# A change to a kernel

A Trainium2 kernel in Tile for eight cores. Each change is traced through the code before it is run; then its result is given, and at the end why.

## The inputs

From the reference program:

~~~python
kernel_name = 'mk_adaln_d1_jaxref_r8_b2a806'
~~~

The reference program's inputs, by name, type and shape, before any split over the cores:

~~~text
L0_attn_hidden_states: bfloat16 [2, 512, 512]
L0_attn_Wq: bfloat16 [512, 4096]
L0_attn_bq: bfloat16 [4096]
L0_attn_Wk: bfloat16 [512, 1024]
L0_attn_bk: bfloat16 [1024]
L0_attn_Wv: bfloat16 [512, 1024]
L0_attn_bv: bfloat16 [1024]
L0_attn_Wo: bfloat16 [4096, 512]
L0_attn_bo: bfloat16 [512]
L0_ffn_gate_w: bfloat16 [8, 512]
L0_ffn_base_w: bfloat16 [512, 512]
L0_ffn_base_b: bfloat16 [512]
L0_ffn_lora_A: bfloat16 [8, 16, 512]
L0_ffn_lora_B: bfloat16 [8, 512, 16]
L0_c: bfloat16 [2, 512]
L0_wmod: bfloat16 [512, 3072]
~~~

## The kernel

This version passes the check below.

~~~python
import contextlib
import numpy as np
import ml_dtypes
import concourse.bass as bass
import concourse.tile as tile
from concourse import mybir
from concourse.libnrt import (
    PhysicalAddress,
    get_dma_mask_from_physical,
    logical_to_physical_core_id,
)
BF = mybir.dt.bfloat16
F32 = mybir.dt.float32
ACTF = mybir.ActivationFunctionType
ALU = mybir.AluOpType
AX = mybir.AxisListType
ENG = mybir.EngineType
EPS = 1e-5
NH = 8
QS = 128.0 ** -0.5
BIG = 3.0e38
def input_shard_spec():
    hd = ("core_b", "hbm")
    return {
        "L0_attn_hidden_states": ("core_a", None, None),
        "L0_c": ("core_a", None),
        "L0_attn_Wq": (None, hd),
        "L0_attn_bq": (hd,),
        "L0_attn_Wk": (None, hd),
        "L0_attn_bk": (hd,),
        "L0_attn_Wv": (None, hd),
        "L0_attn_bv": (hd,),
        "L0_attn_Wo": (hd, None),
    }
def _tables():
    half = 64
    inv = 1.0 / 10000.0 ** (np.arange(half, dtype=np.float32) / half)
    ang = np.arange(512, dtype=np.float32)[None, :] * inv[:, None].astype(np.float32)
    c, s = np.cos(ang), np.sin(ang)
    bf = ml_dtypes.bfloat16
    ident = np.eye(128, dtype=np.float32)
    mask = np.where(np.arange(128)[None, :] <= np.arange(128)[:, None], 0.0, 1e30)
    cs = np.concatenate([np.concatenate([c, c]), np.concatenate([s, -s])], axis=1)
    mk = np.concatenate([np.zeros((128, 384)), mask], axis=1)
    return ident.astype(bf), cs.astype(bf), mk.astype(bf)
def kernel(tc, ins, outs):
    nc = tc.nc
    x, out = ins["L0_attn_hidden_states"], outs[0]
    ident_np, cs_np, mask_np = _tables()
    ident_d = nc.inline_tensor(ident_np, name="ident_d")
    cs_d = nc.inline_tensor(cs_np, name="cs_d")
    mask_d = nc.inline_tensor(mask_np, name="mask_d")
    with contextlib.ExitStack() as st:
        cst = st.enter_context(tc.sbuf_pool(name="cst", bufs=1))
        wk = st.enter_context(tc.sbuf_pool(name="wk", bufs=3))
        pw = st.enter_context(tc.sbuf_pool(name="pw", bufs=4))
        sm = st.enter_context(tc.sbuf_pool(name="sm", bufs=4))
        pss = st.enter_context(tc.psum_pool(name="pss", bufs=3))
        pst = st.enter_context(tc.psum_pool(name="pst", bufs=2))
        psa = st.enter_context(tc.psum_pool(name="psa", bufs=1))
        cpb = psa.tile([128, 512], F32, name="cpb")
        acc = [psa.tile([128, 2, 256], F32, name=f"acc{n}") for n in range(2)]
        def tp_half():
            return pst.tile([128, 512], BF, name="tp")
        pid = nc.sync.partition_id()
        xt = cst.tile([128, 4, 512], BF, name="xt")
        xi = x[0].rearrange("(i p) d -> p i d", p=128)
        c_rows = cst.tile([4, 128], BF, name="c_rows")
        ident = cst.tile([128, 128], BF, name="ident")
        wm1 = cst.tile([128, 4, 1024], BF, name="wm1")
        cs = cst.tile([128, 1024], BF, name="cs")
        maskt = cst.tile([128, 512], BF, name="maskt")
        wkt = cst.tile([128, 4, 256], BF, name="wkt")
        wqt = cst.tile([128, 4, 1024], BF, name="wqt")
        wvt = cst.tile([128, 4, 256], BF, name="wvt")
        b_rows = cst.tile([20, 128], BF, name="b_rows")
        wmod_v = ins["L0_wmod"].rearrange("(k p) n -> p k n", p=128)
        wq_v = ins["L0_attn_Wq"].rearrange("(k p) n -> p k n", p=128)
        nc.sync.dma_start(out=xt[:, 0, :], in_=xi[:, 0])
        nc.scalar.dma_start(out=c_rows[:], in_=ins["L0_c"][0].rearrange("(k p) -> k p", p=128))
        nc.scalar.dma_start(out=ident[:], in_=ident_d[:, :])
        nc.sync.dma_start(out=xt[:, 1, :], in_=xi[:, 1])
        nc.sync.dma_start(out=xt[:, 2:4, :], in_=xi[:, 2:4])
        nc.scalar.dma_start(out=wm1[:, :, 0:512], in_=wmod_v[:, :, 0:512])
        nc.sync.dma_start(out=wm1[:, :, 512:1024], in_=wmod_v[:, :, 512:1024])
        nc.sync.dma_start(out=wkt[:], in_=ins["L0_attn_Wk"].rearrange("(k p) n -> p k n", p=128))
        nc.sync.dma_start(out=wqt[:, :, 0:256], in_=wq_v[:, :, 0:256])
        nc.sync.dma_start(out=cs[:], in_=cs_d[:, :])
        nc.sync.dma_start(out=wvt[:], in_=ins["L0_attn_Wv"].rearrange("(k p) n -> p k n", p=128))
        for name, lo, n in (("L0_attn_bq", 0, 8), ("L0_attn_bk", 8, 2), ("L0_attn_bv", 10, 2),
                            ("L0_attn_bo", 12, 4), ("L0_ffn_base_b", 16, 4)):
            nc.gpsimd.dma_start(out=b_rows[lo:lo + n, :], in_=ins[name].rearrange("(k p) -> k p", p=128))
        nc.gpsimd.dma_start(out=maskt[:], in_=mask_d[:, :])
        nc.sync.dma_start(out=wqt[:, :, 256:1024], in_=wq_v[:, :, 256:1024])
        wot = cst.tile([128, 8, 512], BF, name="wot")
        nc.sync.dma_start(out=wot[:], in_=ins["L0_attn_Wo"].rearrange("(h p) n -> p h n", p=128))
        wm2 = cst.tile([128, 4, 2048], BF, name="wm2")
        nc.sync.dma_start(out=wm2[:], in_=wmod_v[:, :, 1024:3072])
        bw = cst.tile([128, 4, 512], BF, name="bw")
        nc.sync.dma_start(out=bw[:], in_=ins["L0_ffn_base_w"].rearrange("(o p) d -> p o d", p=128))
        la = cst.tile([128, 512], BF, name="la")
        nc.sync.dma_start(out=la[:], in_=ins["L0_ffn_lora_A"].rearrange("e r d -> (e r) d"))
        gw = cst.tile([8, 512], BF, name="gw")
        nc.sync.dma_start(out=gw[:], in_=ins["L0_ffn_gate_w"][:, :])
        lb = cst.tile([128, 4, 8, 16], BF, name="lb")
        for o in range(4):
            nc.sync.dma_start(out=lb[:, o], in_=ins["L0_ffn_lora_B"].rearrange("e (o p) r -> p o e r", p=128)[:, o])
        xo = cst.tile([128, 512], BF, name="xo")
        for g in range(2):
            nc.sync.dma_start(out=xo[g * 64:(g + 1) * 64, :],
                              in_=x[0, bass.ds((pid % 4) * 64 + (256 if g == 0 else 0), 64), :])
        C, S = cs[:, 0:512], cs[:, 512:1024]
        epst = cst.tile([128, 1], F32, name="epst")
        nc.vector.memset(epst[:], EPS)
        oneb = cst.tile([128, 128], BF, name="oneb")
        nc.vector.memset(oneb[:], 1.0 / 512.0)
        nc.scalar.preload_act_table_set("natural_log_exp_and_others")
        tx = [cst.tile([128, 4, 4, 64], BF, name=f"tx{g}") for g in range(2)]
        rx = [cst.tile([128, 4, 4, 64], BF, name=f"rx{g}") for g in range(2)]
        ysend = [cst.tile([64, 512], BF, name=f"ysend{g}") for g in range(2)]
        yall = [cst.tile([64, 8, 512], BF, name=f"yall{g}") for g in range(2)]
        ms = tc.manual_schedule()
        ms.__enter__()
        mv = cst.tile([128, 4, 2], F32, name="mv")
        rs = cst.tile([128, 4], F32, name="rs")
        silT = cst.tile([128, 4], BF, name="silT")
        xn = cst.tile([128, 4, 512], BF, name="xn")
        hT = cst.tile([128, 4, 512], BF, name="hT")
        def stats(i):
            stt = sm.tile([128, 6], F32, name="stt")
            nc.vector.bn_stats(stt[:], xt[:, i, :])
            nc.vector.bn_aggr(mv[:, i, :], stt[:])
        def rstd(i):
            nc.scalar.activation(rs[:, i:i + 2], mv[:, i:i + 2, 1], ACTF.Ln, bias=epst[:])
            nc.scalar.activation(rs[:, i:i + 2], rs[:, i:i + 2], ACTF.Exp, scale=-0.5)
        def norm(i):
            nc.vector.tensor_scalar(xn[:, i, :], xt[:, i, :], mv[:, i, 0:1], rs[:, i:i + 1],
                                    ALU.subtract, ALU.mult)
        def warm(n):
            for _ in range(n):
                nc.tensor.matmul(cpb[:, 0:128], lhsT=oneb[:], rhs=oneb[:], start=True, stop=True)
        hps = [pss.tile([128, 2, 512], BF, name="ps") for _ in range(2)]
        def xtrans(i):
            for k in range(4):
                nc.tensor.transpose(hps[k // 2][:, k % 2, i * 128:(i + 1) * 128],
                                    xn[:, i, k * 128:(k + 1) * 128], ident[:])
        warm(30)
        cT = tp_half()
        nc.tensor.transpose(cT[:, 0:4], c_rows[:], ident[0:4, 0:4])
        warm(16)
        e_c = sm.tile([128, 4], F32, name="e_c")
        nmr = cst.tile([128, 1], F32, name="nmr")
        nc.scalar.activation(e_c[:], cT[:, 0:4], ACTF.Exp, scale=-1.0)
        stats(0)
        stats(1)
        rstd(0)
        stats(2)
        stats(3)
        rstd(2)
        nc.vector.tensor_scalar_add(e_c[:], e_c[:], 1.0)
        nc.vector.reciprocal(e_c[:], e_c[:])
        nc.vector.tensor_tensor(silT[:], cT[:, 0:4], e_c[:], ALU.mult)
        norm(0)
        nc.vector.scalar_tensor_tensor(nmr[:], mv[:, 2, 0:1], -1.0, rs[:, 2:3], ALU.mult, ALU.mult)
        nc.scalar.activation(xn[:, 2, :], xt[:, 2, :], ACTF.Identity, bias=nmr[:], scale=rs[:, 2:3])
        norm(1)
        norm(3)
        warm(12)
        xtrans(0)
        xtrans(1)
        mod_ps = pss.tile([128, 8], F32, name="ps")
        for j in range(8):
            for k in range(4):
                nc.tensor.matmul(mod_ps[:, j:j + 1], lhsT=wm1[:, k, j * 128:(j + 1) * 128],
                                 rhs=silT[:, k:k + 1], start=(k == 0), stop=(k == 3))
        xtrans(3)
        xtrans(2)
        sa = cst.tile([128, 4], F32, name="sa")
        ca1 = cst.tile([128, 4], F32, name="ca1")
        nc.vector.tensor_copy(sa[:], mod_ps[:, 0:4])
        nc.vector.tensor_scalar_add(ca1[:], mod_ps[:, 4:8], 1.0)
        for k in range(4):
            tp = hps[k // 2][:, k % 2, :]
            if k < 2:
                nc.vector.tensor_scalar(hT[:, k, :], tp, ca1[:, k:k + 1], sa[:, k:k + 1], ALU.mult, ALU.add)
            else:
                nc.scalar.activation(hT[:, k, :], tp, ACTF.Identity, bias=sa[:, k:k + 1], scale=ca1[:, k:k + 1])
        bp = tp_half()
        nc.tensor.transpose(bp[:, 0:20], b_rows[:], ident[0:20, 0:20])
        bT = cst.tile([128, 20], F32, name="bT")
        nc.vector.tensor_copy(bT[:], bp[:, 0:20])
        bqs = cst.tile([128, 8], F32, name="bqs")
        nc.vector.tensor_scalar_mul(bqs[:], bT[:, 0:8], -QS)
        ms.__exit__(None, None, None)
        region = []
        def manual(*engines):
            if region:
                region.pop().__exit__(None, None, None)
            if engines:
                region.append(tc.manual_schedule(engines=set(engines)))
                region[0].__enter__()
        manual(ENG.PE, ENG.Pool)
        kr = cst.tile([128, 2, 512], BF, name="kr")
        qr = cst.tile([128, NH, 512], BF, name="qr")
        vt = cst.tile([128, 4, 2, 129], BF, name="vt")
        nc.gpsimd.memset(vt[:, :, :, 128:129], 1.0)
        def rope(dst, ps, bias, scale, fast):
            qb = wk.tile([128, 512], BF, name="qb")
            t1 = wk.tile([128, 512], BF, name="t1")
            t2 = wk.tile([128, 512], BF, name="t2")
            e = nc.vector if fast else nc.gpsimd
            def first():
                nc.scalar.activation(qb[:], ps, ACTF.Identity, bias=bias, scale=scale)
                e.tensor_tensor(t1[:], qb[:], C, ALU.mult)
            def second():
                nc.vector.tensor_tensor(t2[0:64, :], qb[64:128, :], S[64:128, :], ALU.mult)
                nc.vector.tensor_tensor(t2[64:128, :], qb[0:64, :], S[0:64, :], ALU.mult)
                e.tensor_tensor(dst, t1[:], t2[:], ALU.add)
            return [first, second]
        def proj(wt, col):
            ps = pss.tile([128, 512], F32, name="ps")
            for k in (0, 2, 1, 3):
                nc.tensor.matmul(ps[:], lhsT=wt[:, k, col:col + 128], rhs=hT[:, k, :],
                                 start=(k == 0), stop=(k == 3))
            return ps
        def proj_k(g, fast=False):
            ps = proj(wkt, g * 128)
            return rope(kr[:, g, :], ps[:], bT[:, 8 + g:9 + g], 1.0, fast)
        def proj_q(h, fast=False):
            ps = proj(wqt, h * 128)
            return rope(qr[:, h, :], ps[:], bqs[:, h:h + 1], -QS, fast)
        def proj_v(i2):
            ps = pss.tile([128, 512], F32, name="ps")
            for i in (2 * i2, 2 * i2 + 1):
                for k in range(4):
                    nc.tensor.matmul(ps[:, (i % 2) * 256:(i % 2 + 1) * 256],
                                     lhsT=hT[:, k, i * 128:(i + 1) * 128], rhs=wvt[:, k, :],
                                     start=(k == 0), stop=(k == 3))
            nc.scalar.copy(vt[:, 2 * i2:2 * i2 + 2, :, 0:128], ps[:].rearrange("p (i g n) -> p i g n", i=2, g=2))
        mdx = cst.tile([128, 16], F32, name="mdx")
        gb2 = cst.tile([128, 4], F32, name="gb2")
        gabo = cst.tile([128, 4], F32, name="gabo")
        gbb = cst.tile([128, 4], F32, name="gbb")
        bwT = cst.tile([128, 4, 512], BF, name="bwT")
        laT = cst.tile([128, 4, 128], BF, name="laT")
        gwT = cst.tile([128, 4, 8], BF, name="gwT")
        lbT = cst.tile([128, 512], BF, name="lbT")
        xr = cst.tile([128, 4, 128], F32, name="xr")
        xc = cst.tile([128, 4, 128], F32, name="xc")
        mp = cpb[:, 272:288]
        def mod2_mm(part):
            for j in range(part * 4, part * 4 + 4):
                for k in range(4):
                    nc.tensor.matmul(mp[:, j:j + 1], lhsT=wm2[:, k, j * 128:(j + 1) * 128],
                                     rhs=silT[:, k:k + 1], start=(k == 0), stop=(k == 3))
        def mod2():
            sg = sm.tile([128, 16], F32, name="sg")
            ab = sm.tile([128, 16], F32, name="ab")
            nc.vector.tensor_scalar(sg[:], mp, 0.0, 0.5, ALU.is_ge, ALU.subtract)
            nc.vector.tensor_scalar_mul(ab[:], mp, -1.0)
            nc.vector.tensor_tensor(ab[:], ab[:], mp, ALU.max)
            nc.vector.tensor_scalar(ab[:], ab[:], 0.25, 2.0, ALU.max, ALU.mult)
            nc.vector.tensor_tensor(mdx[:], ab[:], sg[:], ALU.mult)
            nc.vector.tensor_copy(mdx[:, 4:8], mp[:, 4:8])
            nc.vector.tensor_scalar_add(mdx[:, 8:12], mp[:, 8:12], 1.0)
            nc.vector.tensor_scalar_mul(gb2[:], mdx[:, 12:16], 2.0)
            nc.vector.tensor_tensor(gabo[:], mdx[:, 0:4], bT[:, 12:16], ALU.mult)
            nc.vector.tensor_tensor(gbb[:], mdx[:, 12:16], bT[:, 16:20], ALU.mult)
        def gb_fold(o):
            nc.vector.tensor_scalar_mul(bw[:, o, :], bw[:, o, :], mdx[:, 12 + o:13 + o])
            lbo = lb[:, o].rearrange("p e r -> p (e r)")
            nc.vector.tensor_scalar_mul(lbo, lbo, gb2[:, o:o + 1])
        later = []
        def const_tp():
            return pss.tile([128, 512], BF, name="ps")
        def const_bw(k):
            tp = const_tp()
            for o in range(4):
                nc.tensor.transpose(tp[:, o * 128:(o + 1) * 128], bw[:, o, k * 128:(k + 1) * 128], ident[:])
            later.append(lambda: nc.vector.tensor_copy(bwT[:, k, :], tp[:]))
        def const_lora():
            tp = pss.tile([128, 544], BF, name="ps")
            for k in range(4):
                nc.tensor.transpose(tp[:, k * 128:(k + 1) * 128], la[:, k * 128:(k + 1) * 128], ident[:])
                nc.tensor.transpose(tp[:, 512 + k * 8:520 + k * 8], gw[:, k * 128:(k + 1) * 128], ident[0:8, 0:8])
            def rest():
                nc.vector.tensor_copy(laT[:].rearrange("p k e -> p (k e)"), tp[:, 0:512])
                nc.vector.tensor_copy(gwT[:].rearrange("p k e -> p (k e)"), tp[:, 512:544])
            later.append(rest)
        def const_lb():
            tp = const_tp()
            for o in range(4):
                nc.tensor.transpose(tp[:, o * 128:(o + 1) * 128], lb[:, o].rearrange("p e r -> p (e r)"), ident[:])
            later.append(lambda: nc.vector.tensor_copy(lbT[:], tp[:]))
        def const_x():
            tp = const_tp()
            for k in range(4):
                nc.tensor.transpose(tp[:, k * 128:(k + 1) * 128], xo[:, k * 128:(k + 1) * 128], ident[:])
            def bc(col):
                return col[:].rearrange("p (k o) -> p k o", o=1).broadcast_to([128, 4, 128])
            def rest():
                nc.vector.tensor_tensor(xr[:], tp[:].rearrange("p (k t) -> p k t", k=4), bc(gabo), ALU.add)
                nc.gpsimd.tensor_tensor(xc[:], xr[:], bc(gbb), ALU.add)
            later.append(rest)
        class Unit:
            def __init__(self, h, tiles, grp):
                self.h, self.tiles, self.grp = h, tiles, grp
            def scores(self):
                h, g = self.h, self.h // 4
                n = len(self.tiles)
                self.off = [0] * n
                for a in range(1, n):
                    self.off[a] = self.off[a - 1] + (self.tiles[a - 1] + 1) * 128
                self.tot = self.off[-1] + (self.tiles[-1] + 1) * 128
                self.nm = sm.tile([128, 2], F32, name="nm")
                self.pr = pw.tile([128, 512], BF, name="pr")
                self.sp = pss.tile([128, 512], F32, name="ps")
                for a, i in enumerate(self.tiles):
                    L = (i + 1) * 128
                    nc.tensor.matmul(self.sp[:, self.off[a]:self.off[a] + L],
                                     lhsT=qr[:, h, i * 128:(i + 1) * 128], rhs=kr[:, g, 0:L],
                                     start=True, stop=True)
            def softmax(self):
                for a, i in enumerate(self.tiles):
                    L = (i + 1) * 128
                    s = self.sp[:, self.off[a]:self.off[a] + L]
                    nc.vector.tensor_tensor_reduce(s, s, maskt[:, 512 - L:512], 1.0, BIG, ALU.add, ALU.min,
                                                   self.nm[:, a:a + 1])
                for a, i in enumerate(self.tiles):
                    L = (i + 1) * 128
                    o = self.off[a]
                    nc.scalar.activation(self.pr[:, o:o + L], self.sp[:, o:o + L], ACTF.Exp, scale=-1.0,
                                         bias=self.nm[:, a:a + 1])
            def transp_mm(self):
                self.tp = pst.tile([128, 512], BF, name="tp")
                self.pt = pw.tile([128, 512], BF, name="pt")
                for j in range(self.tot // 128):
                    nc.tensor.transpose(self.tp[:, j * 128:(j + 1) * 128], self.pr[:, j * 128:(j + 1) * 128], ident[:])
            def transp_evac(self):
                nc.vector.tensor_copy(self.pt[:, 0:self.tot], self.tp[:, 0:self.tot])
            def pv(self):
                h, g = self.h, self.h // 4
                for a, i in enumerate(self.tiles):
                    cp = cpb[:, (i % 2) * 129:(i % 2 + 1) * 129]
                    for j in range(i + 1):
                        p0 = self.off[a] + j * 128
                        nc.tensor.matmul(cp, lhsT=self.pt[:, p0:p0 + 128], rhs=vt[:, j, g, :],
                                         start=(j == 0), stop=(j == i))
        ctx, cn = {}, {}
        def ctx_evac(u):
            c = wk.tile([128, 256], BF, name="cn")
            rl = sm.tile([128, 2], F32, name="rl")
            nc.vector.reciprocal(rl[:], cpb[:, 0:258].rearrange("p (i n) -> p i n", i=2)[:, :, 128])
            for i in range(2):
                nc.scalar.mul(c[:, i * 128:(i + 1) * 128], cpb[:, i * 129:i * 129 + 128], rl[:, i:i + 1])
            cn[u.h] = c
        def ctx_transp(u):
            g = u.h // 4
            tp = pst.tile([128, 512], BF, name="tp")
            for o in (0, 128):
                nc.tensor.transpose(tp[:, o:o + 128], cn[u.h][:, o:o + 128], ident[:])
            c = wk.tile([128, 256], BF, name="ctx")
            if u.grp:
                nc.vector.tensor_scalar_add(c[:], tp[:, 0:256], bT[:, 10 + g:11 + g])
            else:
                nc.scalar.activation(c[:], tp[:, 0:256], ACTF.Identity, bias=bT[:, 10 + g:11 + g])
            ctx[u.h] = c
        def wo(h):
            for n in range(4):
                nc.tensor.matmul(acc[n // 2][:, n % 2, :], lhsT=wot[:, h, n * 128:(n + 1) * 128], rhs=ctx[h][:],
                                 start=(h == 0 and n % 2 == 0), stop=(h == NH - 1 and n % 2 == 1))
        def acc_evac(g):
            for n in range(4):
                src = acc[n // 2][:, n % 2, :].rearrange("p (j t) -> p j t", j=4)
                if n < 2:
                    nc.scalar.activation(tx[g][:, :, n, :], src, ACTF.Copy, scale=mdx[:, n:n + 1])
                else:
                    nc.vector.tensor_scalar_mul(tx[g][:, :, n, :], src, mdx[:, n:n + 1])
        with tc.collective(replica_groups=[list(range(8))], sems=4,
                           shared_outs=[r[:] for r in rx] + [y[:] for y in yall]) as cc:
            def arms():
                for arm in tc.SwitchCoreId([ENG.Pool]):
                    chip = arm.logical - arm.logical % 8
                    yield arm, arm.logical % 8, [
                        logical_to_physical_core_id(chip + r, arm.node_id_4) for r in range(8)]
            def dst_of(arm, phys, ap, sem):
                pa = PhysicalAddress.from_phys(phys, node_id=arm.node_id_4)
                return bass.Dst(ap, rid=pa.rid, pnc=pa.pnc, write_sem=sem.sem)
            def exchange(g):
                for arm, me, phys in arms():
                    b, s = me // 4, me % 4
                    cc.remote_dma_fused([
                        bass.RemoteDMATransfer(
                            dma_engine_mask=0xF << (4 * (s ^ j)), src=tx[g][:, j],
                            dst=dst_of(arm, phys[4 * b + j], rx[g][:, s], cc.sems[g]))
                        for j in range(4)])
                cc.wait_inc(cc.sems[g], 16, acquire=[rx[g][:]])
            def send_y(g):
                for arm, me, phys in arms():
                    if me:
                        cc.remote_dma_fused([bass.RemoteDMATransfer(
                            dma_engine_mask=get_dma_mask_from_physical(phys[me], phys[0]), src=ysend[g][:],
                            dst=dst_of(arm, phys[0], yall[g][:, me], cc.sems[2 + g]))])
            def wait_y(g):
                for arm, me, phys in arms():
                    if not me:
                        cc.wait_inc(cc.sems[2 + g], sum(
                            get_dma_mask_from_physical(phys[r], phys[0]).bit_count() for r in range(1, 8)),
                            acquire=[yall[g][:]])
            def chain(g):
                tok = slice(g * 64, (g + 1) * 64)
                xp = pst.tile([128, 4, 64], F32, name="tp")
                for s in range(4):
                    nc.tensor.matmul(xp[:].rearrange("p k t -> p (k t)"), lhsT=ident[:],
                                     rhs=rx[g][:, s].rearrange("p k t -> p (k t)"), start=(s == 0), stop=(s == 3))
                x1 = sm.tile([128, 4, 64], BF, name="x1")
                nc.vector.tensor_tensor(x1[:], xp[:], xr[:, :, tok], ALU.add)
                sq = sm.tile([128, 4, 64], BF, name="sq")
                nc.vector.tensor_tensor(sq[:], x1[:], x1[:], ALU.mult)
                x1c = sm.tile([128, 4, 64], BF, name="x1c")
                yield
                stp = pst.tile([128, 2, 64], F32, name="tp")
                for k in range(4):
                    nc.tensor.matmul(stp[:, 0, :], lhsT=oneb[:], rhs=x1[:, k, :], start=(k == 0), stop=(k == 3))
                for k in range(4):
                    nc.tensor.matmul(stp[:, 1, :], lhsT=oneb[:], rhs=sq[:, k, :], start=(k == 0), stop=(k == 3))
                var = sm.tile([128, 64], F32, name="var")
                nc.scalar.activation(var[:], stp[:, 0, :], ACTF.Square)
                nc.vector.tensor_tensor(x1c[:], xp[:], xc[:, :, tok], ALU.add)
                nc.vector.tensor_tensor(var[:], stp[:, 1, :], var[:], ALU.subtract)
                nc.scalar.activation(var[:], var[:], ACTF.Ln, bias=epst[:])
                nc.scalar.activation(var[:], var[:], ACTF.Exp, scale=-0.5)
                u = sm.tile([128, 4, 64], F32, name="u")
                nc.vector.tensor_tensor(u[:], x1[:], stp[:, 0:1, :].broadcast_to([128, 4, 64]), ALU.subtract)
                nc.vector.tensor_tensor(u[:], u[:], var[:].rearrange("p (o t) -> p o t", o=1)
                                        .broadcast_to([128, 4, 64]), ALU.mult)
                h2 = sm.tile([128, 4, 64], BF, name="h2")
                for k in range(4):
                    if k % 2 == 0:
                        nc.vector.tensor_scalar(h2[:, k, :], u[:, k, :], mdx[:, 8 + k:9 + k], mdx[:, 4 + k:5 + k],
                                                ALU.mult, ALU.add)
                    else:
                        nc.scalar.activation(h2[:, k, :], u[:, k, :], ACTF.Identity, bias=mdx[:, 4 + k:5 + k],
                                             scale=mdx[:, 8 + k:9 + k])
                yield
                gp = pss.tile([128, 128], F32, name="ps")
                lgp, lowp = gp[0:64, 0:8], gp[:, 64:128]
                for k in range(4):
                    nc.tensor.matmul(lgp, lhsT=h2[:, k, :], rhs=gwT[:, k, :], start=(k == 0), stop=(k == 3))
                for k in range(4):
                    nc.tensor.matmul(lowp, lhsT=laT[:, k, :], rhs=h2[:, k, :], start=(k == 0), stop=(k == 3))
                def base():
                    yp = pss.tile([64, 512], F32, name="ps")
                    for k in range(4):
                        nc.tensor.matmul(yp[:], lhsT=h2[:, k, :], rhs=bwT[:, k, :], start=(k == 0), stop=False)
                    for k in range(4):
                        nc.tensor.matmul(yp[:, k * 128:(k + 1) * 128], lhsT=x1c[:, k, :], rhs=ident[:],
                                         start=False, stop=False)
                    return yp
                if g:
                    yp = base()
                m8 = sm.tile([64, 8], F32, name="m8")
                nc.vector.max(m8[:], lgp)
                nm1 = sm.tile([64, 1], F32, name="nm1")
                nc.vector.tensor_scalar_mul(nm1[:], m8[:, 0:1], -1.0)
                ex = sm.tile([64, 8], F32, name="ex")
                nc.scalar.activation(ex[:], lgp, ACTF.Exp, bias=nm1[:])
                low = sm.tile([128, 64], F32, name="low")
                nc.scalar.copy(low[:], lowp)
                wg = sm.tile([64, 8], F32, name="wg")
                ws = sm.tile([64, 1], F32, name="ws")
                nc.vector.scalar_tensor_tensor(wg[:], lgp, m8[:, 1:2], ex[:], ALU.is_ge, ALU.mult, accum_out=ws[:])
                nc.vector.reciprocal(ws[:], ws[:])
                wx = sm.tile([64, 8, 16], BF, name="wx")
                nc.vector.tensor_scalar_mul(wx[:], wg[:].rearrange("p (e o) -> p e o", o=1)
                                            .broadcast_to([64, 8, 16]), ws[:])
                yield
                tp = tp_half()
                nc.tensor.transpose(tp[:, 0:64], wx[:].rearrange("p e r -> p (e r)"), ident[0:64, 0:64])
                lw = sm.tile([128, 64], BF, name="lw")
                nc.vector.tensor_tensor(lw[:], tp[:, 0:64], low[:], ALU.mult)
                yield
                if not g:
                    yp = base()
                nc.tensor.matmul(yp[:], lhsT=lw[:], rhs=lbT[:], start=False, stop=True)
                nc.scalar.copy(ysend[g][:], yp[:])
                send_y(g)
            adds = []
            def flush():
                for f in list(adds):
                    f.pop(0)()
                    if not f:
                        adds.remove(f)
            adds.append(proj_k(0, True))
            flush()
            adds.append(proj_q(0, True))
            flush()
            adds.append(proj_k(1))
            flush()
            proj_v(0)
            adds.append(proj_q(1, True))
            flush()
            proj_v(1)
            adds.append(proj_q(2))
            flush()
            manual(ENG.PE, ENG.Pool, ENG.DVE, ENG.Activation)
            ua = [Unit(h, [i], 0) for h in range(NH) for i in (3, 2)]
            ub = [Unit(h, [1, 0], 1) for h in range(NH)]
            units = ua + ub
            NU = len(units)
            units[0].scores()
            chA = None
            for t in range(NU):
                if t == 2 * NH:
                    manual(ENG.PE, ENG.Pool)
                if t + 1 < NU:
                    units[t + 1].scores()
                if 2 <= t:
                    units[t - 2].transp_mm()
                if 3 <= t:
                    units[t - 3].pv()
                if 8 <= t < 12:
                    gb_fold(t - 8)
                if t == 10:
                    const_x()
                if t == 11:
                    const_lora()
                if 12 <= t < 16:
                    const_bw(t - 12)
                if t == 16:
                    const_lb()
                units[t].softmax()
                if 3 <= t and units[t - 3].tiles[0] != 3:
                    ctx_evac(units[t - 3])
                if 2 <= t:
                    units[t - 2].transp_evac()
                flush()
                if 4 <= t and units[t - 4].tiles[0] != 3:
                    ctx_transp(units[t - 4])
                while later:
                    later.pop(0)()
                if 6 <= t:
                    u = units[t - 6]
                    if u.tiles[0] != 3:
                        wo(u.h)
                        if u.h == NH - 1 and u.grp == 0:
                            acc_evac(0)
                            exchange(0)
                if t % 2 == 0 and t // 2 + 3 < NH:
                    adds.append(proj_q(t // 2 + 3))
                if 3 <= t < 7:
                    mod2_mm(t - 3)
                if t == 6:
                    later.append(mod2)
            ch = [chain(0), chain(1)]
            u = units[-6:]
            def tr(x):
                x.transp_mm()
                x.transp_evac()
            def pv(x):
                x.pv()
                ctx_evac(x)
            tr(u[4])
            pv(u[3])
            ctx_transp(u[2])
            wo(u[0].h)
            tr(u[5])
            wo(u[1].h)
            pv(u[4])
            ctx_transp(u[3])
            wo(u[2].h)
            pv(u[5])
            ctx_transp(u[4])
            wo(u[3].h)
            next(ch[0])
            ctx_transp(u[5])
            wo(u[4].h)
            next(ch[0])
            wo(u[5].h)
            acc_evac(1)
            exchange(1)
            next(ch[0])
            next(ch[1])
            next(ch[0])
            next(ch[1])
            next(ch[0], None)
            wait_y(0)
            for _ in ch[1]:
                pass
            wait_y(1)
        manual()
        ov = out.rearrange("b (g s p) d -> g p b s d", g=2, p=64)
        for arm in tc.SwitchCoreId([ENG.SP, ENG.Activation]):
            if arm.logical % 8 == 0:
                for g in range(2):
                    o = ov[1 - g]
                    nc.sync.dma_start(out=o[:, 0, 0], in_=ysend[g][:])
                    (nc.scalar if g else nc.sync).dma_start(out=o[:, 0, 1:4], in_=yall[g][:, 1:4])
                    nc.sync.dma_start(out=o[:, 1], in_=yall[g][:, 4:8])
~~~

## The check

Each version is built for the chip and then run in the instruction-level simulator with its race detector on. The run must end, and the outputs must be finite and agree with the reference within bounds. A version can fail by a data race, a semaphore race, a deadlock, NaN or inf, wrong values, a read of memory that it has not written, or a refusal by the build. The simulator fills memory that was never written with NaN and refuses most reads of bytes that still belong to an earlier tile. Tile gives a tile its slot at its first write; tiles of one tag take their slots in the order in which the code first writes them, while other ready work may be reordered; a deadlock over slots is found when the kernel is built.

## Change 1, to the kernel above

~~~diff
--- before.py
+++ after.py
@@ -284,8 +284,8 @@
                 nc.tensor.transpose(tp[:, k * 128:(k + 1) * 128], la[:, k * 128:(k + 1) * 128], ident[:])
                 nc.tensor.transpose(tp[:, 512 + k * 8:520 + k * 8], gw[:, k * 128:(k + 1) * 128], ident[0:8, 0:8])
             def rest():
-                nc.vector.tensor_copy(laT[:].rearrange("p k e -> p (k e)"), tp[:, 0:512])
-                nc.vector.tensor_copy(gwT[:].rearrange("p k e -> p (k e)"), tp[:, 512:544])
+                nc.scalar.copy(laT[:].rearrange("p k e -> p (k e)"), tp[:, 0:512])
+                nc.scalar.copy(gwT[:].rearrange("p k e -> p (k e)"), tp[:, 512:544])
             later.append(rest)
         def const_lb():
             tp = const_tp()
@@ -299,7 +299,9 @@
             def bc(col):
                 return col[:].rearrange("p (k o) -> p k o", o=1).broadcast_to([128, 4, 128])
             def rest():
-                nc.vector.tensor_tensor(xr[:], tp[:].rearrange("p (k t) -> p k t", k=4), bc(gabo), ALU.add)
+                for k in range(4):
+                    nc.scalar.activation(xr[:, k, :], tp[:, k * 128:(k + 1) * 128], ACTF.Identity,
+                                         bias=gabo[:, k:k + 1])
                 nc.gpsimd.tensor_tensor(xc[:], xr[:], bc(gbb), ALU.add)
             later.append(rest)
         class Unit:
@@ -376,7 +378,7 @@
                     nc.scalar.activation(tx[g][:, :, n, :], src, ACTF.Copy, scale=mdx[:, n:n + 1])
                 else:
                     nc.vector.tensor_scalar_mul(tx[g][:, :, n, :], src, mdx[:, n:n + 1])
-        with tc.collective(replica_groups=[list(range(8))], sems=4,
+        with tc.collective(replica_groups=[list(range(8))], sems=5,
                            shared_outs=[r[:] for r in rx] + [y[:] for y in yall]) as cc:
             def arms():
                 for arm in tc.SwitchCoreId([ENG.Pool]):
@@ -395,18 +397,20 @@
                             dst=dst_of(arm, phys[4 * b + j], rx[g][:, s], cc.sems[g]))
                         for j in range(4)])
                 cc.wait_inc(cc.sems[g], 16, acquire=[rx[g][:]])
+            def y_sem(g, me):
+                return cc.sems[2 + g + (me >= 4 and g)]
             def send_y(g):
                 for arm, me, phys in arms():
                     if me:
                         cc.remote_dma_fused([bass.RemoteDMATransfer(
                             dma_engine_mask=get_dma_mask_from_physical(phys[me], phys[0]), src=ysend[g][:],
-                            dst=dst_of(arm, phys[0], yall[g][:, me], cc.sems[2 + g]))])
-            def wait_y(g):
+                            dst=dst_of(arm, phys[0], yall[g][:, me], y_sem(g, me)))])
+            def wait_y(g, ranks=range(1, 8)):
                 for arm, me, phys in arms():
                     if not me:
-                        cc.wait_inc(cc.sems[2 + g], sum(
-                            get_dma_mask_from_physical(phys[r], phys[0]).bit_count() for r in range(1, 8)),
-                            acquire=[yall[g][:]])
+                        cc.wait_inc(y_sem(g, ranks[0]), sum(
+                            get_dma_mask_from_physical(phys[r], phys[0]).bit_count() for r in ranks),
+                            acquire=[yall[g][:, ranks[0]:ranks[-1] + 1]])
             def chain(g):
                 tok = slice(g * 64, (g + 1) * 64)
                 xp = pst.tile([128, 4, 64], F32, name="tp")
@@ -510,25 +514,24 @@
             NU = len(units)
             units[0].scores()
             chA = None
-            for t in range(NU):
-                if t == 2 * NH:
-                    manual(ENG.PE, ENG.Pool)
-                if t + 1 < NU:
-                    units[t + 1].scores()
+            def consts(t):
+                if 7 <= t < 11:
+                    gb_fold(t - 7)
+                if t == 10:
+                    const_lora()
+                if 11 <= t < 15:
+                    const_bw(t - 11)
+                if t == 15:
+                    const_lb()
+                if t == 16:
+                    const_x()
+            def first_loop(t):
+                units[t + 1].scores()
                 if 2 <= t:
                     units[t - 2].transp_mm()
                 if 3 <= t:
                     units[t - 3].pv()
-                if 8 <= t < 12:
-                    gb_fold(t - 8)
-                if t == 10:
-                    const_x()
-                if t == 11:
-                    const_lora()
-                if 12 <= t < 16:
-                    const_bw(t - 12)
-                if t == 16:
-                    const_lb()
+                consts(t)
                 units[t].softmax()
                 if 3 <= t and units[t - 3].tiles[0] != 3:
                     ctx_evac(units[t - 3])
@@ -539,55 +542,85 @@
                     ctx_transp(units[t - 4])
                 while later:
                     later.pop(0)()
-                if 6 <= t:
-                    u = units[t - 6]
-                    if u.tiles[0] != 3:
-                        wo(u.h)
-                        if u.h == NH - 1 and u.grp == 0:
-                            acc_evac(0)
-                            exchange(0)
+                if 6 <= t and units[t - 6].tiles[0] != 3:
+                    wo(units[t - 6].h)
                 if t % 2 == 0 and t // 2 + 3 < NH:
                     adds.append(proj_q(t // 2 + 3))
                 if 3 <= t < 7:
                     mod2_mm(t - 3)
                 if t == 6:
                     later.append(mod2)
+            def second_loop(t):
+                if t + 1 < NU:
+                    units[t + 1].scores()
+                units[t - 2].transp_mm()
+                old = units[t - 3].grp == 0
+                if old:
+                    units[t - 3].pv()
+                consts(t)
+                if t >= 20:
+                    ctx_evac(units[t - 4])
+                units[t].softmax()
+                if old and units[t - 3].tiles[0] != 3:
+                    ctx_evac(units[t - 3])
+                units[t - 2].transp_evac()
+                while later:
+                    later.pop(0)()
+                c = units[t - 5] if t >= 21 else units[t - 4]
+                if t != 20 and c.tiles[0] != 3:
+                    ctx_transp(c)
+                u = units[t - 6]
+                if u.tiles[0] != 3:
+                    wo(u.h)
+                    if u.h == NH - 1 and u.grp == 0:
+                        acc_evac(0)
+                        exchange(0)
+                if not old:
+                    units[t - 3].pv()
+            for t in range(2 * NH):
+                first_loop(t)
+            for t in range(2 * NH, NU):
+                second_loop(t)
+            manual(ENG.PE, ENG.Pool)
             ch = [chain(0), chain(1)]
-            u = units[-6:]
+            u = units
             def tr(x):
                 x.transp_mm()
                 x.transp_evac()
-            def pv(x):
-                x.pv()
-                ctx_evac(x)
-            tr(u[4])
-            pv(u[3])
-            ctx_transp(u[2])
-            wo(u[0].h)
-            tr(u[5])
-            wo(u[1].h)
-            pv(u[4])
-            ctx_transp(u[3])
-            wo(u[2].h)
-            pv(u[5])
-            ctx_transp(u[4])
-            wo(u[3].h)
+            tr(u[22])
+            ctx_evac(u[20])
+            ctx_transp(u[19])
+            wo(u[18].h)
+            u[21].pv()
+            tr(u[23])
+            ctx_transp(u[20])
+            wo(u[19].h)
+            ctx_evac(u[21])
+            u[22].pv()
             next(ch[0])
-            ctx_transp(u[5])
-            wo(u[4].h)
+            ctx_transp(u[21])
+            wo(u[20].h)
+            ctx_evac(u[22])
+            u[23].pv()
             next(ch[0])
-            wo(u[5].h)
+            ctx_transp(u[22])
+            wo(u[21].h)
+            ctx_evac(u[23])
+            wo(u[22].h)
+            next(ch[0])
+            ctx_transp(u[23])
+            wo(u[23].h)
             acc_evac(1)
             exchange(1)
             next(ch[0])
+            next(ch[0], None)
             next(ch[1])
-            next(ch[0])
             next(ch[1])
-            next(ch[0], None)
             wait_y(0)
             for _ in ch[1]:
                 pass
-            wait_y(1)
+            wait_y(1, range(1, 4))
+            wait_y(1, range(4, 8))
         manual()
         ov = out.rearrange("b (g s p) d -> g p b s d", g=2, p=64)
         for arm in tc.SwitchCoreId([ENG.SP, ENG.Activation]):
~~~

### Trace

1. Hunks in order.
- `const_lora.rest`: two evacuations of a `ps` tile move from DVE to ScalarE, into `laT` and `gwT`.
- `const_x.rest`: one DVE add becomes four ScalarE `Identity` activations with bias `gabo[:, k:k + 1]`, writing `xr`.
- `tc.collective`: `sems` goes from 4 to 5.
- `y_sem`, `send_y`, `wait_y`: the semaphore index is now chosen from g and me; `wait_y` takes a rank range and acquires a slice of `yall[g]`.
- Constant work moves into `consts(t)`: `gb_fold` at t=7..10, `const_lora` at 10, `const_bw` at 11..14, `const_lb` at 15, `const_x` at 16.
- The loop splits into `first_loop` (t=0..15) and `second_loop` (t=16..23). `manual(ENG.PE, ENG.Pool)` moves after both. In the second loop, `pv` goes to the end of the trip and `ctx_evac` to the next trip.
- The tail is rewritten over `u = units`, with the chain steps reordered.

2. The two rest hunks. ScalarE may read PSUM in any dtype at element alignment, and it writes SBUF here (the Trainium skill, PSUM page). `tp[:, k * 128:(k + 1) * 128]` is 128 bf16 columns, matching `xr[:, k, :]`. `gabo[:, k:k + 1]` is a [128,1] fp32 bias, as the existing `bias=bT[...]` is. The old add gave tp plus gabo broadcast over tokens; the new form gives the same. `gabo` is written in `mod2`, whose trip is settled in step 5; `const_x` is at t=16. Legal.

3. Semaphores. `2 + g + (me >= 4 and g)`: for g=0 it is 2 for every me. For g=1 it is 3 with me 1..3 (False adds 0) and 4 with me 4..7. The largest index, 4, fits `sems=5`. `wait_y(0)` uses ranks 1..7 on semaphore 2 and sums all seven masks. `wait_y(1, range(1, 4))` uses `y_sem(1, 1)` = 3 and sums ranks 1..3; `range(4, 8)` uses semaphore 4 and ranks 4..7. Each wait counts exactly the senders of its semaphore. The acquired slices are [1:4], [4:8] and, for g=0, [1:8], which cover what the output DMAs read.

4. The second loop's indices by hand. `units[0..15]` are group 0, odd indices holding tile 2; `units[16..23]` are group 1.
- pv: t=16,17,18 run units 13,14,15 with `old` true; evacuations of 13 and 15 follow at 16 and 18. At t=19, `units[16].pv()` ends the trip. t=20 evacuates 16, then runs pv 17; t=23 evacuates 19, then runs pv 20. The tail evacuates 20, runs pv 21, evacuates 21, runs pv 22, evacuates 22, runs pv 23 and evacuates 23. Every `cpb` result is read before the next unit's pv in program order.
- ctx_transp: 13 at t=17, 15 at t=19, none at 20, 16 to 18 at t=21..23, 19 to 23 in the tail; each follows its evacuation.
- wo: 11 at 17, 13 at 19, 15 at 21 with `acc_evac(0)` and `exchange(0)`, then 16 at 22, which starts the second accumulation with `start=True` after the evacuation. Unit 17 is at 23, and 18..23 are in the tail.
- Transposes: units 14..21 in the loop, 22 and 23 by `tr`. All units are covered once.

5. `consts(t)` is called in `first_loop` ahead of `units[t].softmax()` and ahead of `while later: later.pop(0)()`. Is `mod2` done before the first `gb_fold`? The end of `first_loop` has `if t == 6: later.append(mod2)`, placed after that trip's `while later`. Trip 6 therefore drains `later` first and only then appends `mod2`.
Trip 7 runs in this order: `units[8].scores()`, `units[5].transp_mm()`, `units[4].pv()`, `consts(7)`, `units[7].softmax()`, evacuations, flush, ctx_transp, and then `while later`, where `mod2()` runs.
In `consts(7)` the test `7 <= t < 11` holds, so `gb_fold(0)` is issued. It executes `nc.vector.tensor_scalar_mul(bw[:, o, :], bw[:, o, :], mdx[:, 12 + o:13 + o])` with o=0, reading `mdx[:, 12:13]`, and then multiplies `lb[:, 0]` by `gb2[:, 0:1]`.

6. Who has written those bytes by then? `mdx` is allocated with `cst.tile([128, 16], F32, name="mdx")`. Its writers are `nc.vector.tensor_tensor(mdx[:], ab[:], sg[:], ALU.mult)` and the two slice writes after it, all inside `mod2`. `gb2` is written only by `nc.vector.tensor_scalar_mul(gb2[:], mdx[:, 12:16], 2.0)`, also in `mod2`. No memset touches either, and the matmuls of `mod2_mm` write `cpb`, not `mdx`. In the earlier version `gb_fold` began at t=8, one trip after `mod2`; the move to 7 swaps that order.

7. Could reordering rescue it? The region is `manual(ENG.PE, ENG.Pool, ENG.DVE, ENG.Activation)`, so DVE follows the written order, and both `gb_fold(0)` and `mod2` are DVE work. Even under free scheduling, dependencies follow program order: the read comes before the write and would become a write-after-read edge. On every schedule the read of `mdx[:, 12:13]` precedes its first write. As the tile takes its slot at that first write, the read does not even have a slot holding its own data.

8. The remaining folds: t=8,9,10 fold o=1,2,3 after `mod2` at t=7, so only o=0 is early. `const_bw(0)` at t=11 and `const_lb` at t=15 follow all folds, but `bw[:, 0, :]` and `lb[:, 0]` would already carry the bad factor.

9. Slots, briefly. At t=9, `ps` holds `proj_q(7)`, sp(9) and sp(10), with no constant tile then. At t=10 `const_lora` is the third beside sp(10) and sp(11), since `proj_q(7)` is freed in trip 9's flush. At t=16 `const_x` sits beside sp(16) and sp(17). Three slots suffice. In the tail `xp` holds one `tp` slot across `ctx_transp(u[21])`, which uses the other; that other slot is freed by its DVE evacuation before `stp`. The `ch[0]` steps number five for four yields, and `ch[1]` is exhausted by its loop.

10. Weighing. Semaphore counts, unit indices, operand legality and slots hold. The one fault is certain and early: `gb_fold(0)` in trip 7 reads `mdx[:, 12:13]` and `gb2[:, 0:1]` before `mod2` writes them. NaN reaching the output would be its consequence, but the read of never-written memory is met first. The forecast is a failure by such a read.

Verdict before the run: it reads memory that it has not written, or goes out of bounds (chance of passing: 3 in 100).

### Result

The version read memory that it had not written, or went out of bounds.

~~~text
concourse.bass_interp.WorkerFailure: Worker process crashed during simulation: 1 (exit code 1), 2 (exit code 1), 3 (exit code 1), 4 (exit code 1), 5 (exit code 1), 6 (exit code 1), 7 (exit code 1), 8 (exit code 1)
Worker 1 raised RuntimeError: Attempt to read data for sbuf tensor mdx_345 (id: 51) accessed memory that's uninitialized
(The other workers' errors are in this exception's `raised`, and on stderr.)
~~~

## Trying a fix

Step 6 of the trace found this fault: the message's tensor `mdx_345` is `mdx`, read by `gb_fold(0)` in trip 7 ahead of `mod2`. The range `7 <= t < 11` set it off. The repair has to start the folds at trip 8, still ahead of `const_bw(0)`.

~~~diff
--- before.py
+++ after.py
@@ -516,6 +516,6 @@
             chA = None
             def consts(t):
-                if 7 <= t < 11:
-                    gb_fold(t - 7)
+                if 8 <= t < 12:
+                    gb_fold(t - 8)
                 if t == 10:
                     const_lora()
~~~

`mod2` runs in trip 7, so every fold from trip 8 reads written `mdx` and `gb2`. The last fold now shares trip 11 with `const_bw(0)`, but stands before it in `consts`, so the transposes wait for scaled data. No tile is added and the `ps` count stays three. What remains is a fault hidden behind the first, in the second loop, the tail or the split semaphores; their indices and counts recount correctly. Chance of passing: 88 in 100.

The patched version passed the check.

The run bears out the forecast: folds from trip 8 read written `mdx` and `gb2`, and no second fault showed. It proves none of the other hunks alone, and the patched version was not run on a chip. The patch cures the fault and gives up only the folds' move one trip earlier. Another place would be trip 6: a direct call of `mod2()` after `mod2_mm(3)`, in place of the append.

## Why change 1 failed

The rule comes from the code and the message: a read traced before the first write of a tile has no writer to wait for, and `manual` keeps DVE in that written order. The original kernel was protected by `8 <= t < 12`.

A chip (not run) would be harmed: nothing makes the fold wait, so `bw[:, 0, :]` and `lb[:, 0]` would be scaled by whatever SBUF held.

The trace in hindsight. Steps 5 and 6 decided it, and they hold.

Two side remarks were too broad, and neither bears on the fault. Step 4's "Every `cpb` result is read before the next unit's pv" fails for a group 0 unit of tile 3: unit 14's result is read at t=18, after unit 15's pv, which writes other columns. Step 1's remark on the second loop holds only for group 1 units, since at t=16, 17 and 18 `old` keeps pv in its earlier place.

The message shows an unwritten read; step 7's remark that `mdx` lacks a slot remains untested by it. Steps 2, 3, 4 and 9 find no fault; the patched version keeps those lines and passed, though its pass settles nothing about the chip.

To carry over. When work is moved earlier and its inputs come from a deferred callback queue, write out the program order of the append, the drain and the consumer. The drain that writes the inputs must come before the consumer, in an earlier trip or in the same one.
